# A change to a kernel

A Trainium2 kernel in raw Bass. Each change is traced through the code before it is run; then its result is given, and at the end why.

## The inputs

From the reference program:

~~~python
kernel_name = 'mk_flamingo_gated_d1_seqx_r2_ee2f4d'
~~~

The reference program's inputs, by name, type and shape:

~~~text
x: float32 [2, 2048, 512]
ctx_1024: float32 [2, 77, 512]
g_xattn: float32 [1]
g_ffn: float32 [1]
L0_xattn_Wq: float32 [512, 512]
L0_xattn_bq: float32 [512]
L0_xattn_Wk: float32 [512, 512]
L0_xattn_bk: float32 [512]
L0_xattn_Wv: float32 [512, 512]
L0_xattn_bv: float32 [512]
L0_xattn_Wo: float32 [512, 512]
L0_xattn_bo: float32 [512]
L0_ffn_w1: float32 [2048, 512]
L0_ffn_b1: float32 [2048]
L0_ffn_w2: float32 [512, 2048]
L0_ffn_b2: float32 [512]
~~~

## The kernel

This version passes the check below. Parts that the changes do not touch are left out, as marked.

~~~python
from contextlib import ExitStack
import concourse.bass as bass
from concourse import mybir
F32 = mybir.dt.float32
F32R = mybir.dt.float32r
BF16 = mybir.dt.bfloat16
INT8 = mybir.dt.int8
ALU = mybir.AluOpType
ACT = mybir.ActivationFunctionType
AX = mybir.AxisListType
P = 128
D = 512
KD = D // P
HEADS = 16
DK = D // HEADS
B = 2
S = 2048
NK = 77
F = 2048
MF = F // P
CH = 512
TT = CH // P
NT = B * S // P
NC = B * S // CH
# ... lines 25 to 27 left out
MQ = 4
# ... lines 29 to 32 left out
MAGIC = 1.5 * 2.0**23
# ... lines 34 to 37 left out
def idle_turns(nc, sh, bank, n):
    for _ in range(n):
        nc.tensor.transpose(sh.ps[:, bank, 0:P], sh.ident[:], sh.ident[:])
def program(nc, x, x_t, ctx_t, wq_t, wk_t, wv_t, wo_t, bq, bk, bv, bo, w1_t, b1, w2_t, b2, g_xattn, g_ffn,
            eye, group_ones, out):
    with ExitStack() as whole:
        def keep(name, shape, dt=F32):
            return whole.enter_context(nc.sbuf_tensor(name, shape, dt))
        def sem(name):
            return whole.enter_context(nc.semaphore(name))
        sh = Shared()
        sh.x1 = keep("x1", [P, NT, D])
        sh.w1_i8 = keep("w1_i8", [P, KD, F], INT8)
        sh.ident = keep("ident", [P, P])
        sh.b1 = keep("b1_sb", [P, MF])
        sh.gate = keep("gate", [P, 2])
        sh.mean2 = keep("mean2", [P, NT])
        sh.rstd2 = keep("rstd2", [P, NT])
        sh.amax2 = keep("amax2", [P, NT])
        sh.sw1 = keep("sw1", [P, 1])
        sh.sw2 = keep("sw2", [P, 1])
        sh.x1_out = sem("x1_out")
        sh.h_in = [[sem(f"h_in{s}_{q}") for q in range(MF // MQ)] for s in range(2)]
        sh.h_in_kept = [[sem(f"h_in_kept{s}_{q}") for q in range(MF // MQ)] for s in range(2)]
        sh.x1_in = [sem(f"x1_in{s}") for s in range(2)]
        sh.ps = whole.enter_context(nc.psum_tensor("ps", [P, 8, 512], F32))
        sh.x1_dram = nc.dram_tensor("x1_dram", [NC, P, TT, D], F32, kind="Internal").ap()
        sh.h_dram = nc.dram_tensor("h_dram", [NC - KEPT, P, MF, CH], F32, kind="Internal").ap()
        with ExitStack() as early:
            sh.w1_q = early.enter_context(nc.sbuf_tensor("w1_q", [P, KD, F], BF16))
        with ExitStack() as attn:
            def sb(name, shape, dt=F32):
                return attn.enter_context(nc.sbuf_tensor(name, shape, dt))
            sh.wq_hi = sb("wq_hi", [P, KD, D], F32R)
            sh.wq_lo = sb("wq_lo", [P, KD, D], F32R)
            sh.wo_hi = sb("wo_hi", [P, KD, D], F32R)
            sh.wo_lo = sb("wo_lo", [P, KD, D], F32R)
# ... lines 75 to 77 left out
            sh.v = sb("v", [P, B, D])
            sh.bq = sb("bq_sb", [P, KD])
            sh.bo_gate = sb("bo_gate", [P, D])
            sh.pick = sb("pick", [P, GROUPS], F32R)
            sh.ones_g = sb("ones_g", [P, GROUPS, DK])
            sh.prob = sb("prob", [P, SLOTS, 2 * CH])
            attention(nc, sem, sh, x, x_t, ctx_t, wq_t, wk_t, wv_t, wo_t, bq, bk, bv, bo, w1_t, b1, g_xattn,
                      g_ffn, eye, group_ones)
        with ExitStack() as mlp:
            sh.h_q0 = mlp.enter_context(nc.sbuf_tensor("h_q0", [P, MF, CH], BF16))
            sh.w2_q = mlp.enter_context(nc.sbuf_tensor("w2_q", [P, MF, D], BF16))
# ... lines 89 to 95 stand in the diff
              eye, group_ones):
    ps, x1, prob, v = sh.ps, sh.x1, sh.prob, sh.v
    k_hi, k_lo, wq_hi, wq_lo, wo_hi, wo_lo = sh.k_hi, sh.k_lo, sh.wq_hi, sh.wq_lo, sh.wo_hi, sh.wo_lo
    x_v = x.rearrange("(c t p) d -> c p t d", p=P, t=TT)
    xt_v = x_t.rearrange("(k p) (c n) -> k c p n", p=P, n=CH)
    LAST = NC - 1
    with ExitStack() as own:
        def sb(name, shape, dt=F32):
            return own.enter_context(nc.sbuf_tensor(name, shape, dt))
# ... lines 105 to 110 left out
        xr = sb("xr", [P, 2, D])
        row = sb("row", [P, CH])
        xt_hi = sb("xt_hi", [P, KD, CH], F32R)
        xt_lo = sb("xt_lo", [P, KD, CH], F32R)
        q_hi = sb("q_hi", [P, KD, CH], F32R)
        q_lo = sb("q_lo", [P, KD, CH], F32R)
        neg_max = sb("neg_max", [P, TT, P])
        neg_max_t = sb("neg_max_t", [P, CH], F32R)
        c_sb = sb("c_sb", [P, GROUPS, CH])
        c_hi = sb("c_hi", [P, GROUPS, CH], F32R)
        c_lo = sb("c_lo", [P, GROUPS, CH], F32R)
        rsum = sb("rsum", [P, CH])
        rsum_g = sb("rsum_g", [P, CH])
# ... lines 124 to 128 left out
        cen = sb("cen", [P, D])
# ... lines 130 to 135 left out
        W1_T = NT - KD * F // D
# ... lines 137 to 140 left out
        w1_raw = flat_x1[:, W1_T * D:].rearrange("p (k f) -> p k f", k=KD)
        ctx_sb = flat_c[:, 0:KD * B * NK].rearrange("p (k n) -> p k n", k=KD)
        k_t = flat_c[:, 2 * CH:2 * CH + GROUPS * B * NK].rearrange("p (m n) -> p m n", m=GROUPS)
# ... lines 144 to 233 left out
        def batch(c):
            return c // (NC // B)
# ... lines 236 to 260 left out
        with nc.Block() as block:
            @block.sync
            def _(sp):
# ... lines 264 to 273 left out
                def load_xt(n, k):
                    if n >= 2 and k < 2:
                        sp.wait_ge(xt_lo_on, KD * (n - 1 - (n == AHEAD + 1)) + k + 3)
                    elif k >= 2:
# ... lines 278 to 296 left out
                sp.dma_start(bv_sb[:], as_row(bv).to_broadcast([P, D])).then_inc(v_in, 16)
# ... lines 298 to 302 left out
                sp.dma_start(sh.bo_gate[:], as_row(bo).to_broadcast([P, D])).then_inc(wo_in, 16)
# ... lines 304 to 316 left out
                for i in range(1, NC):
                    n = i + 1
                    if AHEAD < n < NC:
# ... lines 320 to 323 left out
                    if W1_T // TT <= i + 2 < NC:
# ... lines 325 to 331 left out
            def _(pe):
                def row_turn(n):
# ... lines 334 to 336 left out
                    elif n == 1:
# ... lines 338 to 378 left out
                def project_q(c, m):
# ... lines 380 to 383 left out
                    elif c >= 2:
                        pe.wait_ge(x1_on, TT * (c - 2) + m + 1)
                    elif m == 0:
# ... lines 387 to 410 left out
                def transpose_max(c):
# ... lines 412 to 414 left out
                    elif c < LAST:
# ... lines 416 to 421 left out
                def scores_by_key(c, g):
# ... lines 423 to 427 left out
                    for k, q in ((k_hi, q_hi), (k_hi, q_lo), (k_lo, q_hi)):
                        for r in range(4):
                            rows = slice(DK * r, DK * (r + 1))
# ... lines 431 to 434 left out
                    for r in range(4):
                        rows = slice(DK * r, DK * (r + 1))
# ... lines 437 to 440 left out
                def values(c, g):
# ... lines 442 to 446 left out
                    for r in range(4):
                        h = 4 * g + r
                        mm = nc.tensor.matmul(ps[DK * r:DK * (r + 1), BC, :], v[:, batch(c), h * DK:(h + 1) * DK],
                                              prob[:, (h // 2) % SLOTS, (h % 2) * CH:(h % 2 + 1) * CH],
                                              start=True, stop=True)
                    mm.then_inc(av_mm, 1)
                def sums(c, g):
                    if g == 0:
                        pe.wait_ge(rsum_on, c)
                    for r in range(4):
                        h = 4 * g + r
                        mm = nc.tensor.matmul(ps[DK * r:DK * (r + 1), BS, :], sh.ones_g[:, g, :],
                                              prob[:, (h // 2) % SLOTS, (h % 2) * CH:(h % 2 + 1) * CH],
# ... lines 460 to 495 left out
                def project_k(m):
                    pe.wait_ge(k_in, 80)
                    bank, at = divmod(m, 3)
                    for k in range(KD):
                        mm = nc.tensor.matmul(ps[:, bank, at * B * NK:(at + 1) * B * NK], wk_raw[:, k, m * P:(m + 1) * P],
# ... lines 501 to 538 left out
                def step(i):
# ... lines 540 to 600 left out
                def last_steps():
# ... lines 602 to 610 left out
                    pe.wait_ge(c_on, GROUPS * NC)
# ... lines 612 to 625 left out
                idle_turns(nc, sh, BS, 10)
                first_step()
                pe.wait_ge(w_lo_on, KD)
                for i in range(1, NC):
                    step(i)
                last_steps()
            @block.scalar
            def _(act):
                def split_k(b):
                    if b:
                        act.wait_ge(s_mm, PAIRS * (NC // B))
                        act.wait_ge(k_split, b)
                        act.wait_ge(k_kept, 1)
                        src = sh.k_t1[:, :, :]
                    else:
                        act.wait_ge(k_biased, GROUPS)
                        act.wait_ge(k_zeroed, 1)
                        src = k_t[:, :, 0:NK]
                    for r in range(4):
                        hi = k_hi[DK * r:DK * (r + 1), :, :].rearrange("p (g r) n -> p g r n", r=4)[:, :, r, :]
                        nc.scalar.copy(hi, src[DK * r:DK * (r + 1)]).then_inc(k_split_hi, 1)
# ... lines 647 to 700 left out
                def c_high(c, g):
                    act.wait_ge(cn_on, GROUPS * c + g + 1)
                    if c == LAST:
                        act.wait_ge(q_mm, KD * NC)
                    elif c:
# ... lines 706 to 713 left out
                def round_w1(k):
                    act.wait_ge(w1max_on, KD + 3)
                    nc.scalar.activation(w1_raw[:, k, :], w1_raw[:, k, :], ACT.Copy, bias=MAGIC,
# ... lines 717 to 751 left out
                def step(i):
                    n = i + 1
                    older, nxt = i >= 2, n < NC
# ... lines 755 to 802 left out
                def last_steps():
                    c_copy(LAST, GROUPS - 1)
                    act.wait_ge(sum_mm, GROUPS * NC)
# ... lines 806 to 831 left out
                for i in range(1, NC):
                    step(i)
                last_steps()
            @block.vector
            def _(dve):
# ... lines 837 to 860 left out
                def q_scale(c, m):
# ... lines 862 to 864 left out
                    nc.vector.tensor_tensor(bank, bank, row[:], ALU.mult).then_inc(q_scaled, 1)
                def q_low(c, m):
                    dve.wait_ge(q_hi_on, KD * c + m + 1)
                    nc.vector.scalar_tensor_tensor(q_lo[:, m, :], ps[:, q_bank(c, m), :],
                                                   sh.bq[:, m:m + 1], q_hi[:, m, :].bitcast(F32), ALU.add,
                                                   ALU.subtract).then_inc(q_lo_on, 1)
                def add_bv(b):
                    dve.wait_ge(v_mm, b + 1)
                    nc.vector.tensor_tensor(v[0:NK, b, :], ps[0:NK, W0 + b, :], bv_sb[0:NK, :], ALU.add
# ... lines 874 to 881 left out
                def divide(c, g):
# ... lines 883 to 889 left out
                    nc.vector.tensor_tensor(c_sb[:, g, :], c_sb[:, g, :], rsum_g[:], ALU.mult).then_inc(cn_on, 1)
# ... lines 891 to 894 left out
                def half_reciprocals(c, s):
                    cols = slice(s * CH // 2, (s + 1) * CH // 2)
# ... lines 897 to 899 left out
                    nc.vector.reciprocal(rsum[:, cols], ps[:, BS, cols]).then_inc((rsum_first_on, rsum_on)[s], 1)
# ... lines 901 to 904 left out
                def last_divide(g):
                    dve.wait_ge(c_on, GROUPS * LAST + g + 1)
                    dve.wait_ge(last_row_mm, g + 1)
                    nc.vector.tensor_tensor(c_sb[:, g, :], c_sb[:, g, :], ps[:, g, :], ALU.mult).then_inc(cn_on, 1)
                def residual(c, t):
# ... lines 910 to 912 left out
                    nc.vector.scalar_tensor_tensor(x1[:, n_, :], ps[:, out_bank(c, t), :], sh.gate[:, 0:1], x1[:, n_, :],
                                                   ALU.mult, ALU.add).then_inc(x1_on, 1)
# ... lines 915 to 949 left out
                def w1_scale():
# ... lines 951 to 953 left out
                    nc.vector.tensor_scalar(sh.sw1[:], wmax[:, 1:2], MIN_RANGE, 1.0 / QP, ALU.max,
                                            ALU.mult).then_inc(sw1_on, 1)
                    dve.wait_ge(sw1_on, 1)
                    nc.vector.reciprocal(wmax[:, 2:3], sh.sw1[:]).then_inc(w1max_on, 1)
                def first_step():
# ... lines 959 to 973 left out
                    nc.vector.tensor_scalar(sh.bo_gate[:], sh.bo_gate[:], sh.gate[:, 0:1], None,
                                            ALU.mult).then_inc(bog_on, 1)
# ... lines 976 to 981 left out
                def step(i):
# ... lines 983 to 1005 left out
                    elif i == AHEAD - 1:
# ... lines 1007 to 1011 left out
                    elif i == AHEAD - 1:
# ... lines 1013 to 1022 left out
                    if i + 2 < NC:
# ... lines 1024 to 1057 left out
                for r in range(4):
                    q = slice(DK * r, DK * (r + 1))
# ... lines 1060 to 1074 left out
                for m in range(GROUPS):
                    bank, at = divmod(m, 3)
                    nc.vector.tensor_scalar(k_t[:, m, :], ps[:, bank, at * B * NK:(at + 1) * B * NK], bk_sb[:, m:m + 1], float(DK) ** -0.5,
                                            ALU.add, ALU.mult).then_inc(k_biased, 1)
                first_step()
                for i in range(1, NC):
                    step(i)
                last_steps()
            @block.gpsimd
            def _(pool):
                def rstd_1(c):
                    pool.wait_ge(ln1_aggr, TT * c + TT)
                    nc.gpsimd.tensor_scalar(ve1[:], mv1[:, :, 1], EPS, 1.0, ALU.add, ALU.mult).then_inc(ln1_ve, 1)
# ... lines 1088 to 1095 left out
                def rstd_2(c):
                    cols = slice(c * TT, (c + 1) * TT)
                    pool.wait_ge(ln2_aggr, TT * c + TT)
                    nc.gpsimd.tensor_tensor(ve2[:], mv2[:, :, 1], eps_t[:], ALU.add).then_inc(ln2_ve, 1)
                    nc.gpsimd.tensor_copy(sh.mean2[:, cols], mv2[:, :, 0]).then_inc(ln2_mean, 1)
                    pool.wait_ge(ln2_ve, c + 1)
                    nc.gpsimd.tensor_tensor(sh.rstd2[:, cols], ve2[:], minus_half[:], ALU.pow).then_inc(ln2_rstd, 1)
                def normalize2(c):
                    cols = slice(c * TT, (c + 1) * TT)
                    pool.wait_ge(ln2_rstd, c + 1)
                    pool.wait_ge(ln2_mean, c + 1)
                    nc.gpsimd.tensor_scalar(neg_mean[:], sh.mean2[:, cols], -1.0, 0.0, ALU.mult,
                                            ALU.add).then_inc(normal_on, 1)
# ... lines 1109 to 1111 left out
                    for t in range(TT):
                        xa = x1[:, TT * c + t, :]
                        nc.gpsimd.tensor_scalar(xa, xa, neg_mean[:, t:t + 1], sh.rstd2[:, TT * c + t:TT * c + t + 1],
                                                ALU.add, ALU.mult).then_inc(normal_on, 1)
# ... lines 1116 to 1120 left out
                def narrow_w1(k):
# ... lines 1122 to 1124 left out
                    nc.gpsimd.tensor_scalar(sh.w1_i8[:, k, :], w1_raw[:, k, :], -MAGIC, 1.0, ALU.add,
                                            ALU.mult).then_inc(w1_narrow, 1)
                def add_bias(c, t):
# ... lines 1128 to 1131 left out
                    nc.gpsimd.tensor_tensor(xa, xa, sh.bo_gate[:], ALU.add).then_inc(xg_on, 1)
                def split_k(b):
                    if b:
                        pool.wait_ge(w1_narrow, 3)
                        pool.wait_ge(s_mm, PAIRS * (NC // B))
                    src = sh.k_t1[:, :, :] if b else k_t[:, :, 0:NK]
                    for r in range(4):
                        pool.wait_ge(k_split_hi, 4 * b + r + 1)
                        q = slice(DK * r, DK * (r + 1))
                        hi = k_hi[q, :, :].bitcast(F32).rearrange("p (g r) n -> p g r n", r=4)[:, :, r, :]
                        last = nc.gpsimd.tensor_tensor(k_lo[q, :, :], src[q], hi, ALU.subtract)
                    last.then_inc(k_split, 1)
# ... lines 1144 to 1166 left out
                def step(i):
                    n = i + 1
                    nxt = n < NC
                    if batch(i) != batch(i - 1):
                        split_k(batch(i))
                    if i == 2:
                        narrow_w1(0)
                    if nxt and i >= 2:
                        for t in range(TT):
                            add_bias(n, t)
                    if i in (LAST - 2, LAST - 1):
                        normalize2(i - (LAST - 2))
                    if nxt:
                        for k in range(KD if n == AHEAD else 2):
                            xt_low(n, k)
                    else:
                        pool.wait_ge(q_mm, KD * NC)
                        for k in range(KD):
                            nc.gpsimd.tensor_copy(sh.w1_q[:, k, :], sh.w1_i8[:, k, :])
                    for g in range(GROUPS):
                        c_low(i - 1, g)
                    if i >= 2:
                        rstd_2(i - 2)
                    if nxt and n != AHEAD:
                        xt_low(n, 2)
                        xt_low(n, 3)
                    if i == 1:
                        for t in range(TT):
                            add_bias(n, t)
                    if n + 1 < NC:
                        rstd_1(n + 1)
                    if 2 <= i <= KD:
                        narrow_w1(i - 1)
# ... lines 1200 to 1204 left out
                nc.gpsimd.memset(mean_w[:], 1.0 / D).then_inc(mean_w_on, 1)
# ... lines 1206 to 1214 left out
                for i in range(1, NC):
                    step(i)
                last_steps()
def hidden(nc, sem, sh, w2_t, b2):
    ps, x1, hmax, x1_out = sh.ps, sh.x1, sh.hmax, sh.x1_out
    NJ = NC // 2
    PT = 2 * TT
# ... lines 1222 to 1226 left out
    h_kept = x1[:, :, :].rearrange("p t d -> p (t d)").rearrange("p (m n) -> p m n", m=MF)
    with ExitStack() as own:
        def sb(name, shape, dt=F32):
            return own.enter_context(nc.sbuf_tensor(name, shape, dt))
        xq_t = sh.h_sb[:, 1].rearrange("p q m n -> p (q m n)").bitcast(BF16).rearrange(
            "p (c k n) -> p c k n", c=NC, k=KD)
        w1_q = sh.w1_q
        w2_raw = sh.h_sb[:, 0].rearrange("p q m n -> p (q m) n")
        h_ring = sh.xo[:, :, :, :].rearrange("p s t d -> p (s t d)").rearrange("p (r n) -> p r n", r=RING)
        ident_b = sb("ident_b", [P, P], BF16)
        y = sb("y", [P, YS, D])
        xq = sb("xq", [P, YS, D], BF16)
        w2m = sb("w2m", [P, MF])
        xmax = sb("xmax", [P, NT])
        sc = sb("sc", [P, 8])
        rs2 = sb("rs2", [P, NT])
# ... lines 1243 to 1257 left out
        words_on = sem("words_on")
        h_mm = sem("h_mm")
        h_on = sem("h_on")
        hmax_on = sem("hmax_on")
        h_out = [sem(f"h_out{s}") for s in range(RING)]
        w2max_on = sem("w2max_on")
        w2max_mm = sem("w2max_mm")
        w2_rounded = sem("w2_rounded")
        w2_done = sem("w2_done")
# ... lines 1267 to 1274 stand in the diff
            return (scaled_dve, BY_DVE.index(u) + 1) if u in BY_DVE else (scaled_act, u + 1 - sum(v < u for v in BY_DVE))
        def rounded_value(u):
            return ROUNDED.index(u) + 1
        def first_bank(m):
            return (4, 6, 0)[m] if m < 3 else 2 * (m % 2)
        with nc.Block() as block:
            @block.sync
            def _(sp):
                w2_v = w2_t.rearrange("(m p) d -> p m d", p=P)
                def store_h(j, m):
                    sp.wait_ge(h_on, MF * j + m + 1)
                    if not isinstance(j, int):
                        apart(sp)
                    pair = slice(2 * j, 2 * j + 2) if isinstance(j, int) else bass.ds(2 * j, 2)
# ... lines 1289 to 1297 left out
                sp.dma_start(sh.b2[:], b2.rearrange("(o d) -> o d", o=1).to_broadcast([P, D])).then_inc(b2_in, 16)
                with sp.Fori(1, NJ - KEPT // 2) as j:
                    for m in range(MF):
                        store_h(j, m)
                sp.wait_ge(x1_out, 16 * NC)
                sp.wait_ge(b2_in, 16)
                for s in range(RING):
                    sp.wait_ge(h_out[s], 16 * (NJ - KEPT // 2) * (MF // RING))
                sp.wait_ge(hmax_on, MF * (NJ - 1))
                for s in range(2):
                    sp.dma_start(sh.xo[:, s, :, :], sh.x1_dram[NC - KEPT + s]).then_inc(sh.x1_in[s], 16)
                sp.wait_ge(h_mm, MF * (NJ - 1))
                for q in range(NJ - 1):
                    sp.dma_start(sh.h_sb[:, 1, q, :, :], sh.h_dram[1][:, q * MQ:(q + 1) * MQ, :]
                                 ).then_inc(sh.h_in[1][q], 16)
                for q in range(MF // MQ):
                    sp.wait_ge(w2_done, q + 1)
                    sp.dma_start(sh.h_sb[:, 0, q, :, :], sh.h_dram[0][:, q * MQ:(q + 1) * MQ, :]
                                 ).then_inc(sh.h_in[0][q], 16)
            @block.tensor
            def _(pe):
                def transposes(n, u):
                    pe.wait_ge(xq_on, n - PT + 1)
                    if isinstance(n, int) and n == PT:
                        pe.wait_ge(ident_b_on, 1)
                        pe.wait_ge(h_on, 1)
                    if not isinstance(n, int) or n >= PT + 2:
                        pe.wait_ge(xqt_on, n - PT - 1)
                    bank = ps[:, T0 if u % 2 == 0 else T1, 0:256].bitcast(BF16)
                    for k in range(KD):
# ... lines 1328 to 1349 stand in the diff
                                                  xq_t[:, one(2 * j + s), k, :], start=(k == 0),
                                                  stop=(k == KD - 1))
                            if by_half and k == KD - 1 and s == 0:
                                mm.then_inc(h_mm, 1)
                        mm.then_inc(h_mm, 1)
                        if last and m == 1:
                            pe.wait_ge(w2max_on, MF + 1)
                            nc.tensor.transpose(ps[:, TW, 0:P], sc[:, 5:6].to_broadcast([P, P]),
                                                sh.ident[:]).then_inc(w2max_mm, 1)
                        if m in T_AT and not last:
                            transposes(PT * (j + 1) + T_AT.index(m), T_AT.index(m))
                idle_turns(nc, sh, TX, 4)
                pe.wait_ge(xmax_on, 2)
                nc.tensor.transpose(ps[:, TX, 0:P], sc[:, 0:1].to_broadcast([P, P]), sh.ident[:]).then_inc(xmax_mm, 1)
                pe.wait_ge(xmax_on, 3)
                for k in range(KD):
                    mm = nc.tensor.transpose(turned(PT - 1)[:, k * P:(k + 1) * P], x1[:, PT - 1, k * P:(k + 1) * P],
# ... lines 1367 to 1377 stand in the diff
                with pe.Fori(1, NJ - 1) as j:
                    step(j, False, False)
                step(NJ - 1, False, True)
                idle_turns(nc, sh, 6, 16)
            @block.scalar
            def _(act):
                def transposed(j, u):
                    act.wait_ge(xqt_mm, PT * (j - 1) + u + 1)
                    dst = xq_t[:, one(2 * j + u // TT), :, (u % TT) * P:(u % TT + 1) * P]
                    if not isinstance(j, int):
                        dst = dst.rearrange("p o k n -> p (o k) n")
                    bank = ps[:, T0 if u % 2 == 0 else T1, 0:256].bitcast(BF16)
                    nc.scalar.copy(dst, bank.rearrange("p (k n) -> p k n", k=KD)).then_inc(xqt_on, 1)
# ... lines 1391 to 1397 stand in the diff
                            if m == 0:
                                act.wait_ge(y_on, NT - PT)
                        else:
                            dst = h_ring[:, m % RING, :]
# ... lines 1402 to 1411 stand in the diff
                        nc.scalar.activation(dst.rearrange("p (s n) -> p s n", s=2),
                                             ps[:, bank:bank + 2, :], ACT.Gelu,
                                             bias=b1s[:, m:m + 1], scale=sc[:, 4:5]).then_inc(h_on, 1)
                        if m in T_AT and not last:
                            transposed(j + 1, T_AT.index(m))
                act.wait_ge(xs_on, 2)
                for u in range(PT):
                    if u not in BY_DVE:
                        if u >= YS:
                            act.wait_ge(words_on, rounded_value(u - YS))
                        if u == PT - 1:
                            act.wait_ge(turned_last, 1)
                        nc.scalar.activation(y[:, u % YS, :], turned(u), ACT.Copy, bias=MAGIC,
                                             scale=sc[:, 3:4]).then_inc(scaled_act, 1)
                act.wait_ge(xs_on, 5)
                step(0, False)
                with act.Fori(1, NJ - 1) as j:
                    step(j, False)
                step(NJ - 1, True)
            @block.vector
            def _(dve):
                nc.vector.tensor_tensor(xmax[:], sh.amax2[:], sh.rstd2[:], ALU.mult).then_inc(xmax_on, 1)
# ... lines 1434 to 1438 left out
                nc.vector.tensor_scalar(sc[:, 2:3], sc[:, 1:2], MIN_RANGE, 1.0 / QP, ALU.max,
                                        ALU.mult).then_inc(xs_on, 1)
# ... lines 1441 to 1443 left out
                def scaled(u):
                    if u >= YS:
                        dve.wait_ge(words_on, rounded_value(u - YS))
                    nc.vector.tensor_scalar(y[:, u % YS, :], turned(u), sc[:, 3:4], MAGIC, ALU.mult,
                                            ALU.add).then_inc(scaled_dve, 1)
                def rounded(u):
                    dve.wait_ge(*scaled_value(u))
# ... lines 1451 to 1458 stand in the diff
                    rounded(u)
                nc.vector.tensor_scalar(rs2[:], sh.rstd2[:], sc[:, 3:4], None, ALU.mult).then_inc(xs_on, 1)
                nc.vector.tensor_tensor(sc[:, 4:5], sc[:, 2:3], sh.sw1[:], ALU.mult).then_inc(xs_on, 1)
                dve.wait_ge(xs_on, 4)
                nc.vector.tensor_scalar(b1s[:], sh.b1[:], sc[:, 4:5], None, ALU.mult).then_inc(xs_on, 1)
                rounded(7)
                def round_tile(n, u):
                    dve.wait_ge(y_on, n - PT + 1)
                    if not isinstance(n, int) or n >= PT + YS:
                        dve.wait_ge(xqt_mm, n - YS - PT + 1)
                    apart(dve)
                    nc.vector.tensor_scalar(xq[:, u % YS, :], y[:, u % YS, :], MAGIC, -MAGIC, ALU.add,
                                            ALU.add).then_inc(xq_on, 1)
                def step(j, last):
                    for m in range(MF):
# ... lines 1474 to 1484 stand in the diff
                            nc.vector.tensor_reduce(hmax[:, n + 1:n + 2], src[:, CH:2 * CH], AX.X, ALU.max,
                                                    apply_absolute_value=True).then_inc(hmax_on, 1)
                            continue
                        nc.vector.tensor_reduce(dst, src, AX.X, ALU.max, apply_absolute_value=True).then_inc(hmax_on, 1)
                        if last and m == 0:
                            dve.wait_ge(w2max_mm, 1)
                            nc.vector.tensor_reduce(sc[:, 6:7], ps[:, TW, 0:P], AX.X, ALU.max).then_inc(w2max_on, 1)
                            dve.wait_ge(w2max_on, MF + 2)
                            nc.vector.tensor_scalar(sh.sw2[:], sc[:, 6:7], MIN_RANGE, 1.0 / QP, ALU.max,
                                                    ALU.mult).then_inc(w2max_on, 1)
                            dve.wait_ge(w2max_on, MF + 3)
                            nc.vector.reciprocal(sc[:, 7:8], sh.sw2[:]).then_inc(w2max_on, 1)
                        if m in W2_AT and not last and not isinstance(j, int):
                            k = bass.ds((j - 1) * (MF // 2) + W2_AT.index(m), 1)
                            nc.vector.tensor_reduce(w2m[:, k], w2_raw[:, k, :], AX.X, ALU.max,
                                                    apply_absolute_value=True).then_inc(w2max_on, 1)
                step(0, False)
                dve.wait_ge(w2_in, 16)
                with dve.Fori(1, NJ - 1) as j:
                    step(j, False)
# ... lines 1505 to 1507 left out
                step(NJ - 1, True)
            @block.gpsimd
            def _(pool):
                def normalized(n):
                    if n < PT + YS:
                        pool.wait_ge(words_on, PT)
                    else:
                        pool.wait_ge(xq_on, n - YS - PT + 1)
                    nc.gpsimd.tensor_scalar(y[:, n % YS, :], x1[:, n, :], sh.mean2[:, n:n + 1], rs2[:, n:n + 1],
                                            ALU.subtract, ALU.mult).then_inc(y_on, 1)
                nc.gpsimd.tensor_copy(ident_b[:], sh.ident[:]).then_inc(ident_b_on, 1)
                pool.wait_ge(xs_on, 3)
                for n in range(PT, NT):
                    normalized(n)
                pool.wait_ge(w2max_on, MF + 4)
                for q in range(4):
                    w = w2_raw[:, 4 * q:4 * q + 4, :]
                    nc.gpsimd.tensor_scalar(w, w, sc[:, 7:8], MAGIC, ALU.mult, ALU.add).then_inc(w2_rounded, 1)
                    pool.wait_ge(w2_rounded, q + 1)
                    nc.gpsimd.tensor_scalar(sh.w2_q[:, 4 * q:4 * q + 4, :], w, -MAGIC, 1.0, ALU.add, ALU.mult
                                            ).then_inc(w2_done, 1)
def output(nc, sem, sh, out):
    ps, w2_q, h_sb, xo, x1_in = sh.ps, sh.w2_q, sh.h_sb, sh.xo, sh.x1_in
# ... lines 1531 to 1536 stand in the diff
            return own.enter_context(nc.sbuf_tensor(name, shape, dt))
        h_q = (sh.h_q0, sb("h_q1", [P, MF, CH], BF16))
        hs = sb("hs", [P, 6])
        b2s = sb("b2s", [P, D])
        hs_on = sem("hs_on")
        hmax_mm = sem("hmax_mm")
        h_rnd_first = sem("h_rnd_first")
        hq_first = sem("hq_first")
# ... lines 1545 to 1547 left out
        y_mm = sem("y_mm")
        out_on = sem("out_on")
        out_done = [sem(f"out_done{s}") for s in range(2)]
        def at(a, j, s):
            return a[s + (2 * (j - 1) if j else NC - KEPT)]
        def h_piece(j, s, q):
            return h_sb[:, s, q, :, :] if j % 2 else h_kept[:, q * MQ:(q + 1) * MQ, s, :]
        def h_in(j, s, q):
            return sh.h_in[s][q] if j % 2 else sh.h_in_kept[s][q]
        def h_in_value(j):
            return 16 * ((j + 1) // 2)
        with nc.Block() as block:
            @block.sync
            def _(sp):
# ... lines 1562 to 1568 stand in the diff
                                     ).then_inc(h_in(j, s, q), 16)
                def load_x1(j, s):
                    sp.wait_ge(out_done[s], 16 * j)
                    sp.dma_start(xo[:, s, :, :], at(sh.x1_dram, j, s)).then_inc(x1_in[s], 16)
                def store(j, s):
                    sp.wait_ge(out_on, TT * (2 * j + s) + TT)
                    sp.dma_start(at(out_v, j, s), xo[:, s, :, :]).then_inc(out_done[s], 16)
# ... lines 1576 to 1580 left out
                load_h(2, 1, range(2, NQ))
                load_h(3, 0)
                store(0, 1)
                load_x1(1, 1)
                load_h(3, 1)
                for j in range(1, NJ - 1):
                    for s in range(2):
# ... lines 1588 to 1607 stand in the diff
                            mm = nc.tensor.matmul(ps[:, 4 * s + t, :], h_q[s][:, m, t * P:(t + 1) * P], w2_q[:, m, :],
                                                  start=(m == 0), stop=(m == MF - 1))
                        mm.then_inc(y_mm, 1)
                idle_turns(nc, sh, 6, 4)
                pe.wait_ge(hs_on, 1)
# ... lines 1613 to 1633 stand in the diff
                        act.wait_ge(y_mm, TT * (u - 1))
                    for q in range(NQ):
                        act.wait_ge(h_rnd, NQ * (u - 1) + q + 1)
                        nc.scalar.activation(h_q[u % 2][:, q * MQ:(q + 1) * MQ, :], h_piece(u // 2, u % 2, q),
                                             ACT.Copy, bias=-MAGIC).then_inc(hq_on, 1)
            @block.vector
            def _(dve):
                nc.vector.tensor_reduce(hs[:, 0:1], sh.hmax[:], AX.X, ALU.max).then_inc(hs_on, 1)
                dve.wait_ge(hmax_mm, 1)
                nc.vector.tensor_reduce(hs[:, 1:2], ps[:, 7, 0:P], AX.X, ALU.max).then_inc(hs_on, 1)
                dve.wait_ge(hs_on, 2)
                nc.vector.tensor_scalar(hs[:, 2:3], hs[:, 1:2], MIN_RANGE, 1.0 / QP, ALU.max,
                                        ALU.mult).then_inc(hs_on, 1)
                dve.wait_ge(hs_on, 3)
                nc.vector.reciprocal(hs[:, 3:4], hs[:, 2:3]).then_inc(hs_on, 1)
                dve.wait_ge(hs_on, 4)
                def rounded(j, s):
                    for q in range(NQ):
                        src = h_piece(j, s, q)
                        if j:
                            dve.wait_ge(h_in(j, s, q), h_in_value(j))
                        nc.vector.tensor_scalar(src, src, hs[:, 3:4], MAGIC, ALU.mult, ALU.add).then_inc(h_rnd, 1)
                def results(j, s):
                    for t in range(TT):
# ... lines 1658 to 1668 stand in the diff
                nc.vector.tensor_scalar(b2s[:], sh.b2[:], hs[:, 4:5], None, ALU.mult).then_inc(hs_on, 1)
                rounded(0, 1)
                for u in range(NC):
                    if u < NC - 2:
                        rounded(u // 2 + 1, u % 2)
                    results(u // 2, u % 2)
            @block.gpsimd
            def _(pool):
                pool.wait_ge(hs_on, 6)
                with pool.Fori(0, NJ) as j:
                    for s in range(2):
                        pool.wait_ge(x1_in[s], 16 * j + 16)
                        for t in range(TT):
                            nc.gpsimd.tensor_tensor(xo[:, s, t, :], xo[:, s, t, :], b2s[:], ALU.add
# ... lines 1683 to 1685 left out
def kernel(x, ctx_1024, g_xattn, g_ffn, L0_xattn_Wq, L0_xattn_bq, L0_xattn_Wk, L0_xattn_bk, L0_xattn_Wv,
# ... lines 1687 to 1697 left out
    data = {
        "x": np.asarray(x).reshape(B * S, D), "x_t": t(np.asarray(x).reshape(B * S, D)), "ctx_t": t(np.asarray(ctx_1024).reshape(B * NK, D)),
# ... lines 1700 to 1708 left out
    out = nc.dram_tensor("out_0", (B * S, D), F32, kind="ExternalOutput").ap()
# ... lines 1710 to 1712 left out
    return r.results[0]["out_0"].reshape(B, S, D)
~~~

## The check

Each version is built for the chip and then run in the instruction-level simulator with its race detector on. The run must end, and the outputs must be finite and agree with the reference within bounds. A version can fail by a data race, a semaphore race, a deadlock, NaN or inf, wrong values, a read of memory that it has not written, or a refusal by the build. The simulator fills memory that was never written with NaN and refuses most reads of bytes that still belong to an earlier tile. The race detector takes semaphore waits and drains, with what follows from them, as order. Queue order serves between TensorE's matmuls and transposes, except in the row-tile case below; on another engine it does not order a compute instruction's write after an earlier compute instruction's read, whatever the distance. It also counts as data races, when nothing orders them, two engines on one PSUM bank and 32-partition quadrant, reads included; two matmuls from different row tiles of one tiling mode into one bank and quadrant; and two Pool instructions in which different Q7 cores both read or both write the same 16 partitions, the cores being counted from each operand's start partition. A wait on an engine's compute instruction covers its earlier compute instructions. Most reads of SBUF or PSUM bytes last written under another tensor's name are refused, padding included.

## Change 1, to the kernel above

~~~diff
--- before.py
+++ after.py
@@ -89,7 +89,7 @@
             sh.h_sb = mlp.enter_context(nc.sbuf_tensor("h_sb", [P, 2, MF // MQ, MQ, CH], F32))
             sh.xo = mlp.enter_context(nc.sbuf_tensor("xo", [P, 2, TT, D], F32))
             sh.b2 = mlp.enter_context(nc.sbuf_tensor("b2_sb", [P, D], F32))
-            sh.hmax = mlp.enter_context(nc.sbuf_tensor("hmax", [P, NC // 2 * MF + 1], F32))
+            sh.hmax = mlp.enter_context(nc.sbuf_tensor("hmax", [P, NC // 2 * MF + 2], F32))
             hidden(nc, sem, sh, w2_t, b2)
             output(nc, sem, sh, out)
 def attention(nc, sem, sh, x, x_t, ctx_t, wq_t, wk_t, wv_t, wo_t, bq, bk, bv, bo, w1_t, b1, g_xattn, g_ffn,
@@ -1267,8 +1267,8 @@
         T0, T1, TX, TW = 4, 5, 3, 7
         def one(j):
             return j if isinstance(j, int) else bass.ds(j, 1)
-        BY_DVE = (2, 5)
-        ROUNDED = (0, 2, 1, 3, 4, 5, 6, 7)
+        BY_DVE = (1, 5)
+        ROUNDED = (0, 1, 2, 3, 4, 5, 6, 7)
         def turned(u):
             return ps[:, (u + TT) % 8, :]
         def scaled_value(u):
@@ -1328,22 +1328,27 @@
                         mm = nc.tensor.transpose(bank[:, k * P:(k + 1) * P], xq[:, u % YS, k * P:(k + 1) * P],
                                                  ident_b[:])
                     mm.then_inc(xqt_mm, 1)
-                def half(m, s):
-                    pe.wait_ge(words_on, PT if s else TT)
-                    if m == 2 and s == 0:
-                        pe.wait_ge(*scaled_value(TT))
+                def first_pair(m, pr):
+                    pe.wait_ge(words_on, 2 * pr + 2)
+                    if pr == 0 and m:
+                        pe.wait_ge(*scaled_value(2 * m))
+                    cols = slice(pr * CH // 2, (pr + 1) * CH // 2)
                     for k in range(KD):
-                        mm = nc.tensor.matmul(ps[:, first_bank(m) + s, :], w1_q[:, k, m * P:(m + 1) * P],
-                                              xq_t[:, s, k, :], start=(k == 0), stop=(k == KD - 1))
-                    if s:
-                        mm.then_inc(h_mm, 1)
+                        nc.tensor.matmul(ps[:, first_bank(m), cols], w1_q[:, k, m * P:(m + 1) * P],
+                                         xq_t[:, 0, k, cols], start=(k == 0), stop=(k == KD - 1))
+                def second_half(m):
+                    pe.wait_ge(words_on, PT)
+                    for k in range(KD):
+                        mm = nc.tensor.matmul(ps[:, first_bank(m) + 1, :], w1_q[:, k, m * P:(m + 1) * P],
+                                              xq_t[:, 1, k, :], start=(k == 0), stop=(k == KD - 1))
+                    mm.then_inc(h_mm, 1)
                 def step(j, first, last):
                     if not first:
                         pe.wait_ge(xqt_on, PT * j)
                     for m in range(3 if first else 0, MF):
                         if not first or m > 3:
                             pe.wait_ge(h_on, MF * j + m - 1)
-                        by_half = last and m == MF - 1
+                        by_half = last and m >= MF - 2
                         for k, s in ([(k, s) for s in range(2) for k in range(KD)] if by_half else
                                      [(k, s) for k in range(KD) for s in range(2)]):
                             mm = nc.tensor.matmul(ps[:, 2 * (m % 2) + s, :], w1_q[:, k, m * P:(m + 1) * P],
@@ -1367,11 +1372,12 @@
                                              sh.ident[:])
                 mm.then_inc(turned_last, 1)
                 pe.wait_ge(*scaled_value(0))
-                idle_turns(nc, sh, T0, 8)
+                idle_turns(nc, sh, T0, 6)
+                for pr in range(2):
+                    for m in range(3):
+                        first_pair(m, pr)
                 for m in range(3):
-                    half(m, 0)
-                for m in range(3):
-                    half(m, 1)
+                    second_half(m)
                     if m in T_AT:
                         transposes(PT + T_AT.index(m), T_AT.index(m))
                 step(0, True, False)
@@ -1391,7 +1397,8 @@
                 def step(j, last):
                     is_first = isinstance(j, int) and j == 0
                     for m in range(MF):
-                        act.wait_ge(h_mm, MF * j + m + 1)
+                        late = 1 if last and m == MF - 1 else 0
+                        act.wait_ge(h_mm, MF * j + m + 1 + late)
                         bank = first_bank(m) if is_first else 2 * (m % 2)
                         if last:
                             dst = h_kept[:, m, :]
@@ -1402,10 +1409,10 @@
                             act.wait_ge(h_out[m % RING], 16 * ((MF // RING) * j + m // RING))
                             if not isinstance(j, int) or m >= RING:
                                 act.wait_ge(hmax_on, MF * j + m + 1 - RING)
-                        if last and m == MF - 1:
+                        if last and m >= MF - 2:
                             nc.scalar.activation(dst[:, 0:CH], ps[:, bank, :], ACT.Gelu,
                                                  bias=b1s[:, m:m + 1], scale=sc[:, 4:5]).then_inc(h_on, 1)
-                            act.wait_ge(h_mm, MF * j + m + 2)
+                            act.wait_ge(h_mm, MF * j + m + 2 + late)
                             nc.scalar.activation(dst[:, CH:2 * CH], ps[:, bank + 1, :], ACT.Gelu,
                                                  bias=b1s[:, m:m + 1], scale=sc[:, 4:5]).then_inc(h_on, 1)
                             continue
@@ -1451,8 +1458,8 @@
                     nc.vector.tensor_scalar(xq_t[:, u // TT, :, (u % TT) * P:(u % TT + 1) * P],
                                             y[:, u % YS, :].rearrange("p (k n) -> p k n", k=KD), -MAGIC, 1.0,
                                             ALU.add, ALU.mult).then_inc(words_on, 1)
-                scaled(2)
-                for u in (0, 2, 1, 3):
+                scaled(1)
+                for u in range(TT):
                     rounded(u)
                 scaled(5)
                 for u in (4, 5, 6):
@@ -1474,11 +1481,12 @@
                         if m in Q_AT and not last:
                             u = Q_AT.index(m)
                             round_tile(PT * (j + 1) + u, u)
-                        dve.wait_ge(h_on, MF * j + m + 1)
+                        late = 1 if last and m == MF - 1 else 0
+                        dve.wait_ge(h_on, MF * j + m + 1 + late)
                         src = h_kept[:, m, :] if last else h_ring[:, m % RING, :]
-                        n = MF * j + m
+                        n = MF * j + m + late
                         dst = hmax[:, n:n + 1] if isinstance(n, int) else hmax[:, bass.ds(n, 1)]
-                        if last and m == MF - 1:
+                        if last and m >= MF - 2:
                             nc.vector.tensor_reduce(dst, src[:, 0:CH], AX.X, ALU.max,
                                                     apply_absolute_value=True).then_inc(hmax_on, 1)
                             dve.wait_ge(h_on, n + 2)
@@ -1531,6 +1539,7 @@
     out_v = out.rearrange("(c t p) d -> c p t d", p=P, t=TT)
     NJ = NC // 2
     NQ = MF // MQ
+    LAST_BANKS = (7, 0)
     h_kept = sh.x1[:, :, :].rearrange("p t d -> p (t d)").rearrange("p (m s n) -> p m s n", m=MF, s=2)
     with ExitStack() as own:
         def sb(name, shape, dt=F32):
@@ -1562,7 +1571,7 @@
                 def load_h(j, s, qs=range(NQ)):
                     for q in qs:
                         if j == 2 and s == 0:
-                            sp.wait_ge(hq_first, MQ * (q + 1))
+                            sp.wait_ge(hq_first, MQ * (q + 1) + 1)
                         elif j >= 2:
                             sp.wait_ge(hq_on, NQ * (2 * (j - 2) + s - 1) + q + 1)
                         sp.dma_start(h_piece(j, s, q), at(sh.h_dram, j, s)[:, q * MQ:(q + 1) * MQ, :]
@@ -1588,20 +1597,36 @@
                         store(j, s)
                         load_x1(j + 1, s)
                 store(NJ - 1, 0)
-                for t in range(TT):
+                for t in range(TT - 1):
                     sp.wait_ge(out_on, TT * (NC - 1) + t + 1)
                     sp.dma_start(at(out_v, NJ - 1, 1)[:, t, :], xo[:, 1, t, :]).then_inc(out_done[1], 16)
+                for c in range(2):
+                    cols = slice(c * D // 2, (c + 1) * D // 2)
+                    sp.wait_ge(out_on, TT * NC + c)
+                    sp.dma_start(at(out_v, NJ - 1, 1)[:, TT - 1, cols], xo[:, 1, TT - 1, cols]
+                                 ).then_inc(out_done[1], 16)
                 sp.wait_ge(out_done[0], 16 * NJ)
-                sp.wait_ge(out_done[1], 16 * (NJ - 1 + TT))
+                sp.wait_ge(out_done[1], 16 * (NJ + TT))
             @block.tensor
             def _(pe):
                 def step(j, s):
                     u = 2 * j + s
+                    first = isinstance(j, int) and j == 0
                     for t in range(TT):
-                        if not isinstance(j, int):
+                        if not first:
                             pe.wait_ge(out_on, TT * u + t - 7)
-                        if isinstance(j, int) and t == TT - 1:
+                        if first and t == TT - 1:
                             pe.wait_ge(hs_on, 2)
+                        if isinstance(u, int) and u == NC - 1 and t == TT - 1:
+                            for c in range(2):
+                                cols = slice(c * D // 2, (c + 1) * D // 2)
+                                if c:
+                                    pe.wait_ge(out_on, TT * (u - 1) + 1)
+                                for m in range(MF):
+                                    mm = nc.tensor.matmul(ps[:, LAST_BANKS[c], cols], h_q[s][:, m, t * P:(t + 1) * P],
+                                                          w2_q[:, m, cols], start=(m == 0), stop=(m == MF - 1))
+                                mm.then_inc(y_mm, 1)
+                            continue
                         for m in range(MF):
                             if t == 0 and m % MQ == 0:
                                 pe.wait_ge(hq_on, NQ * (u - 1) + m // MQ + 1)
@@ -1613,21 +1638,29 @@
                 nc.tensor.transpose(ps[:, 7, 0:P], hs[:, 0:1].to_broadcast([P, P]), sh.ident[:]).then_inc(hmax_mm, 1)
                 idle_turns(nc, sh, 6, 14)
                 for m in range(MF):
-                    pe.wait_ge(hq_first, m + 1)
                     for t in range(TT):
+                        if t == 0:
+                            pe.wait_ge(hq_first, m + 2 if m else 1)
+                        elif m == 0 and t == TT // 2:
+                            pe.wait_ge(hq_first, 2)
                         mm = nc.tensor.matmul(ps[:, t, :], h_q[0][:, m, t * P:(t + 1) * P], w2_q[:, m, :],
                                               start=(m == 0), stop=(m == MF - 1))
                         if m == MF - 1:
                             mm.then_inc(y_mm, 1)
                 step(0, 1)
-                with pe.Fori(1, NJ) as j:
+                with pe.Fori(1, NJ - 1) as j:
                     step(j, 0)
                     step(j, 1)
+                step(NJ - 1, 0)
+                step(NJ - 1, 1)
             @block.scalar
             def _(act):
                 for m in range(MF):
-                    act.wait_ge(h_rnd_first, m + 1)
-                    nc.scalar.activation(h_q[0][:, m, :], h_kept[:, m, 0, :], ACT.Copy,
+                    cols = slice(0 if m else CH // 2, CH)
+                    act.wait_ge(h_rnd_first, m + 2)
+                    if m == 0:
+                        act.wait_ge(hq_first, 1)
+                    nc.scalar.activation(h_q[0][:, m, cols], h_kept[:, m, 0, cols], ACT.Copy,
                                          bias=-MAGIC).then_inc(hq_first, 1)
                 for u in range(1, NC):
                     if u >= 2:
@@ -1658,11 +1691,25 @@
                         n = TT * (2 * j + s) + t
                         dve.wait_ge(y_mm, n + 1)
                         dve.wait_ge(xb_on, n + 1)
+                        if n == NT - 1:
+                            for c in range(2):
+                                cols = slice(c * D // 2, (c + 1) * D // 2)
+                                dve.wait_ge(y_mm, n + 1 + c)
+                                nc.vector.scalar_tensor_tensor(xo[:, s, t, cols], ps[:, LAST_BANKS[c], cols], hs[:, 4:5],
+                                                               xo[:, s, t, cols], ALU.mult, ALU.add).then_inc(out_on, 1)
+                            continue
                         nc.vector.scalar_tensor_tensor(xo[:, s, t, :], ps[:, 4 * s + t, :], hs[:, 4:5],
                                                        xo[:, s, t, :], ALU.mult, ALU.add).then_inc(out_on, 1)
-                for m in range(MF):
-                    src = h_kept[:, m, 0, :]
+                def scaled_first(m, cols):
+                    src = h_kept[:, m, 0, cols]
                     nc.vector.tensor_scalar(src, src, hs[:, 3:4], MAGIC, ALU.mult, ALU.add).then_inc(h_rnd_first, 1)
+                scaled_first(0, slice(0, CH // 2))
+                dve.wait_ge(h_rnd_first, 1)
+                nc.vector.tensor_scalar(h_q[0][:, 0, 0:CH // 2], h_kept[:, 0, 0, 0:CH // 2], -MAGIC, 1.0, ALU.add,
+                                        ALU.mult).then_inc(hq_first, 1)
+                scaled_first(0, slice(CH // 2, CH))
+                for m in range(1, MF):
+                    scaled_first(m, slice(0, CH))
                 nc.vector.scalar_tensor_tensor(hs[:, 4:5], hs[:, 2:3], sh.sw2[:, 0:1], sh.gate[:, 1:2], ALU.mult,
                                                ALU.mult).then_inc(hs_on, 1)
                 dve.wait_ge(hs_on, 5)
~~~

### Trace

1. Hunks in order.
- `hmax` widens from 65 to 66 columns.
- `BY_DVE` becomes (1, 5); `ROUNDED` becomes 0..7.
- `half` gives way to `first_pair` (column halves of bank `first_bank(m)`) and `second_half`; `by_half` covers m = 14, 15 (`h_mm`).
- PE prologue: 6 idle turns on bank 4, new loop order.
- ACT `step`: `late` on the `h_mm` waits, split Gelu for m ≥ 14.
- DVE prologue: `scaled(1)`, `rounded` 0..3.
- DVE `step`: `late` on `h_on` and the `hmax` index.
- `LAST_BANKS = (7, 0)`.
- `load_h`: `hq_first` wait plus 1.
- SP: last tile stored in two halves; `out_done[1]` total.
- PE output `step`: `first`, split last tile, peeled last trip, `hq_first` waits.
- ACT first copies: `cols`, `h_rnd_first`, `hq_first`.
- DVE `results` split; `scaled_first`; DVE now increments `hq_first`.

2. Constants: NC = 8, NJ = 4, PT = 8, MF = 16, NT = 32, TT = 4. `turned(u)` lies in bank (u+4)%8: u = 0..3 in banks 4..7, u = 4..7 in banks 0..3. `scaled_value` with (1, 5): u0 act 1, u1 dve 1, u2 act 2, u3 act 3, u4 act 4, u5 dve 2, u6 act 5, u7 act 6. ACT's loop skips 1 and 5, which agrees. DVE rounds in order 0..7, so `words_on` = u+1 matches `ROUNDED`. YS is left out. `scaled(5)` follows four `rounded` calls, so its wait `rounded_value(5 - YS)` ≤ 4 is met for YS ≥ 2; the `scaled(1)` wait applies only for YS = 1, where every tile would share one slot.

3. Does `first_pair` overwrite an unread `turned` bank? pr = 0: `words_on` ≥ 2 covers tiles 0 and 1, which are columns 0:256 of `xq_t[:, 0]`.
- m = 0, bank 4: `scaled_value(0)` was waited before the idle turns.
- m = 1, bank 6 holds `turned(2)`: waits `scaled_value(2)`, act 2.
- m = 2, bank 0 holds `turned(4)`: waits `scaled_value(4)`, act 4.
pr = 1 waits `words_on` ≥ 4 for columns 256:512. `second_half` waits 8, after `rounded(7)`, which followed all scaling, so banks 5, 7 and 1 are free. During `first_pair` ACT and DVE read banks 5, 7, 1, 2, 3 only. ACT's u = 4 waits at most `words_on` 4, which needs no TensorE work from this loop, so no cycle forms.

4. Two groups in one bank. The pr = 0 group finishes its four k matmuls before pr = 1 starts. The Trainium skill, "PSUM — Partial Sum Buffer", states that a first matmul clears the written-bits of the bank but not the data, and warns about two groups open at once. These are sequential: the pr = 0 half keeps its sums and is never accumulated again. ACT reads both banks after `h_mm` from `second_half`, which covers the earlier matmuls.

5. `h_mm` on the last trip, j = 3. m = 13 gives 62; m = 14 gives 63 (s = 0) and 64; m = 15 gives 65 and 66. ACT m = 14: waits 48+14+1 = 63, then 64. m = 15: 48+15+1+1 = 65, then 66. All four match. While ACT reads bank 0, PE writes bank 1, then banks 2 and 3. PE's `h_on` waits: m = 14 waits 61 (Gelu of m = 12, banks 0, 1), m = 15 waits 62 (m = 13, banks 2, 3); both precede the extra increments.

6. `h_on` and `hmax`. ACT gives 63, 64 for m = 14 and 65, 66 for m = 15. DVE m = 14: waits 63, n = 62, writes column 62, waits n+2 = 64, writes column 63. m = 15: waits 65, n = 64, column 64, waits 66, column 65. Columns 0..65 are each written once, so the reduce over all of `sh.hmax` in `output`, in the next block, reads written bytes only. SP's waits of 48 on `hmax_on` and `h_mm` lie below the changed counts.

7. `h_rnd_first`: 1 is m0 first half, 2 is m0 second half, m ≥ 1 gives m+2. ACT waits m+2, which fits. DVE's read of the first half follows `dve.wait_ge(h_rnd_first, 1)`. Its bf16 write to `h_q[0][:, 0, 0:256]` and ACT's write to 256:512 are disjoint; fp32 in and bf16 out in SBUF is the form `rounded` uses for `xq_t`.

8. `hq_first` now has two incrementing engines. Can value 1 come from either? ACT's first increment sits behind `act.wait_ge(hq_first, 1)`, so only DVE can give 1; value m+2 is ACT's copy m. PE: m = 0, t = 0, 1 read columns 0:256 after 1; t = 2 waits 2; m ≥ 1 waits m+2, up to 17, which is the total. `load_h(2, 0)` for piece q waits 4(q+1)+1, ACT's copy m = 4q+3: q = 0 gives 5, q = 3 gives 17. DVE's read of `h_kept` precedes it through value 1. The rewrite of `h_q[0]` at u = 2 waits `y_mm` 4, after all first-chunk matmuls.

9. PE output `step`. For j = 3, now an int, `first` is false, so the `out_on` wait stays; `step(0, 1)` behaves as before. u = 6 waits 17..20 and u = 7 waits 21..24, the reads of the same banks two chunks earlier. `hq_on` waits stay at t = 0. Last tile, c = 0: bank 7, columns 0:256, after `out_on` 24 (n = 23, bank 7). c = 1: bank 0 was last used by n = 24, whose read is increment 25; the wait is 4·6+1 = 25. `y_mm` gives 32 and 33.

10. Bank conflict at the end? DVE reads bank 7 after `y_mm` 32 while PE writes bank 0; DVE's reads for n = 25..30 use banks 1, 2, 3, 4, 5, 6. The c = 1 read waits 33. Bank 0 columns 256:512 are freshly started by `start=(m == 0)`. `xb_on` 32 is waited before both halves; its increment line is left out and unchanged. `out_on` gives 32 and 33.

11. SP: t = 0..2 wait 29..31, halves wait `TT * NC + c` = 32 and 33. `out_done[1]`: three chunk stores, three tiles, two halves make 8 × 16 = 128 = 16·(4+4). `load_x1(3, 1)` waits 48 in SP's own program before the tail stores are issued, so that count stays unambiguous. SP lines 1576 to 1580 are left out.

12. Weighing. Every shifted count in steps 5 to 11 matches its producer, and no bank is shared without a wait. The riskiest new items are the two-engine `hq_first`, closed by `act.wait_ge(hq_first, 1)`, and the write into bank 0, closed by `pe.wait_ge(out_on, TT * (u - 1) + 1)`. The version should pass.

Verdict before the run: it passes the check (chance of passing: 85 in 100).

### Result

The version passed the check. It also gave the right result on a Trainium2 chip.

## Why change 1 passed

A near version failed with a data race:

~~~text
PsumBankConflict: PSUM bank conflict (core 0): DVE READ(ps) and the earlier PE WRITE(ps) both use PSUM bank 7, partitions 0-31, and nothing orders them: the earlier instruction is PE instruction #3014 and engine DVE is only synchronized with PE instructions through #2998.
Prior Instruction I-6810 :  PE Matmult out=[dt.float32@ps_set+3840:[[4096, 128], [1, 256]]] in=[dt.bfloat16@w2_q_set+7936:[[8192, 128], [1, 256]], dt.bfloat16@h_q1_set+8064:[[8192, 128], [1, 128]]] start_tensor_calc=False stop_tensor_calc=True tile_size=(128, 128) tile_position=(0, 0)  update:S[y_mm]++1
[cut]
~~~

From that version to this one:

~~~diff
--- before.py
+++ after.py
@@ -1540,4 +1540,5 @@
     NJ = NC // 2
     NQ = MF // MQ
+    LAST_BANKS = (7, 0)
     h_kept = sh.x1[:, :, :].rearrange("p t d -> p (t d)").rearrange("p (m s n) -> p m s n", m=MF, s=2)
     with ExitStack() as own:
@@ -1620,6 +1621,8 @@
                             for c in range(2):
                                 cols = slice(c * D // 2, (c + 1) * D // 2)
+                                if c:
+                                    pe.wait_ge(out_on, TT * (u - 1) + 1)
                                 for m in range(MF):
-                                    mm = nc.tensor.matmul(ps[:, 4 * s + t, cols], h_q[s][:, m, t * P:(t + 1) * P],
+                                    mm = nc.tensor.matmul(ps[:, LAST_BANKS[c], cols], h_q[s][:, m, t * P:(t + 1) * P],
                                                           w2_q[:, m, cols], start=(m == 0), stop=(m == MF - 1))
                                 mm.then_inc(y_mm, 1)
@@ -1693,5 +1696,5 @@
                                 cols = slice(c * D // 2, (c + 1) * D // 2)
                                 dve.wait_ge(y_mm, n + 1 + c)
-                                nc.vector.scalar_tensor_tensor(xo[:, s, t, cols], ps[:, 4 * s + t, cols], hs[:, 4:5],
+                                nc.vector.scalar_tensor_tensor(xo[:, s, t, cols], ps[:, LAST_BANKS[c], cols], hs[:, 4:5],
                                                                xo[:, s, t, cols], ALU.mult, ALU.add).then_inc(out_on, 1)
                             continue
~~~

The riskiest place is the last output tile, split into two column halves. DVE reads half c = 0 after `dve.wait_ge(y_mm, n + 1 + c)`, value 32, while TensorE goes on with the 16 matmuls of half c = 1. The Trainium skill, "PSUM — Partial Sum Buffer", states that two engines on one bank and quadrant collide even at disjoint columns, so the halves must lie in different banks. `LAST_BANKS = (7, 0)` puts them in banks 7 and 0. `pe.wait_ge(out_on, TT * (u - 1) + 1)`, value 25, orders the write into bank 0 after DVE's read of tile n = 24 there.

The near version kept both halves in `ps[:, 4 * s + t, cols]`, bank 7. Its message names PE instruction #3014: output offset 3840 = 7·512 + 256, 256 columns wide, `stop_tensor_calc=True`, `y_mm`++, which is the last matmul of c = 1. DVE was synchronized only through #2998, 16 matmuls earlier, the end of c = 0. The DVE instruction is cut from the message; the one DVE read of bank 7 that waits for the end of c = 0 (`y_mm` 32) and no further is the c = 0 `scalar_tensor_tensor`. The near version on a chip: not run; the skill page reports status 1004 and wrong reads for such a pair.

The trace in hindsight. One sentence of step 3 is false: ACT and DVE do not read only banks 5, 7, 1, 2, 3 during `first_pair`. Bank 5 is already read by `words_on` 2, and ACT may still read `turned(2)` in bank 6 and `turned(4)` in bank 0 while TensorE writes bank 4. The waits `scaled_value(2 * m)` order those reads before the writes into banks 6 and 0, so the step's conclusion holds. Step 10 decided it: DVE reads bank 7 at `y_mm` 32 while TensorE writes bank 0. Step 9 supplied the wait of 25 on `out_on` that frees bank 0. The counts in steps 5, 6, 8 and 11 recount correctly (`h_mm` 63 to 66, `hq_first` total 17, `out_done[1]` 128). Step 2 rested on the unprinted YS, step 10 on the unprinted `xb_on` increment, and step 11 on left-out SP lines; the pass settles these three for this build. Step 12 named the bank 0 write as risky through its wait; the near run shows that the choice of two banks is what prevents the conflict.

To carry over. When a matmul output is split by columns so that another engine can read the first part while TensorE writes the second, check that the parts lie in different PSUM banks. Check also that the borrowed bank has a wait on its last reader.
